# A change to a kernel

A Trainium2 kernel in raw Bass. Each change is traced through the code before it is run; then its result is given, and at the end why.

## The inputs

The reference program's inputs, by name, type and shape:

~~~text
dense_ctx: float32 [1024, 16]
ids: int32 [1024, 24]
tbl_0: float32 [1000, 16]
tbl_1: float32 [125000, 16]
tbl_2: float32 [125000, 16]
tbl_3: float32 [1250, 16]
tbl_4: float32 [1000, 16]
tbl_5: float32 [12500, 16]
tbl_6: float32 [1250, 16]
tbl_7: float32 [12500, 16]
tbl_8: float32 [1000, 16]
tbl_9: float32 [1250, 16]
tbl_10: float32 [1000, 16]
tbl_11: float32 [1250, 16]
tbl_12: float32 [12500, 16]
tbl_13: float32 [1250, 16]
tbl_14: float32 [1000, 16]
tbl_15: float32 [1250, 16]
tbl_16: float32 [1250, 16]
tbl_17: float32 [12500, 16]
tbl_18: float32 [1000, 16]
tbl_19: float32 [125000, 16]
tbl_20: float32 [125000, 16]
tbl_21: float32 [125000, 16]
tbl_22: float32 [1250, 16]
tbl_23: float32 [125000, 16]
W_top1: float32 [208, 512]
b_top1: float32 [512]
W_top2: float32 [512, 256]
b_top2: float32 [256]
W_top3: float32 [256, 1]
L0_rec_W0: float32 [576, 64]
L0_rec_W1: float32 [1536, 64]
L0_rec_W2: float32 [1536, 64]
~~~

## The kernel

This version passes the check below.

~~~python
from contextlib import ExitStack
import numpy as np
import concourse.bass as bass
from concourse import mybir
F32 = mybir.dt.float32
BF16 = mybir.dt.bfloat16
I32 = mybir.dt.int32
ALU = mybir.AluOpType
ACT = mybir.ActivationFunctionType
AX_X = mybir.AxisListType.X
P = 128
B, F, D = 1024, 24, 16
H = 64
TILES = B // P
COLS = D * P
BLK = 512
HALF = 2 * BLK
PARTS = 3
FP = PARTS * F
N1 = 512
N2 = 256
JS = F // 2 + 1
J_CHUNK = P // F
L1_CHUNKS = -(-JS // J_CHUNK)
L1_ROWS = [F * min(J_CHUNK, JS - J_CHUNK * c) for c in range(L1_CHUNKS)]
COMMON_ROWS = J_CHUNK * F
FIELD_GROUPS, FIELDS = 3, 8
UNIT_GROUPS, UNITS = 4, 16
L2_CHUNKS = FIELD_GROUPS * UNIT_GROUPS
SEL_L1 = 0
SEL_COMMON = SEL_L1 + L1_CHUNKS * COMMON_ROWS
SEL_ROWS = SEL_COMMON + COMMON_ROWS
SEL_FIELDS = SEL_ROWS + FIELD_GROUPS * P
SEL_COLS = SEL_FIELDS + F
L2_ITEMS = [("L2", g, j, h) for h in range(2) for g in range(FIELD_GROUPS) for j in range(UNIT_GROUPS)]
L1_ITEMS = [("L1", c, 0, h) for h in range(2) for c in range(L1_CHUNKS)]
SETS = 2 * FIELD_GROUPS
LAG = 3
PAIR_BUFS = 6
PRO = len(L1_ITEMS)
class Plan:
    def __init__(self, l1_at=(), common_at=(), common_slot=(), side=(), split_at=None, place={}):
        self.side, self.split_at, self.common_at = dict(side), split_at, common_at
        rest = iter(L2_ITEMS)
        places = dict(zip(l1_at, L1_ITEMS))
        count = len(L2_ITEMS) + len(l1_at)
        self.items = [places[n] if n in places else next(rest) for n in range(count)]
        self.sets = [[n for n, w in enumerate(self.items) if w[0] == "L2" and (w[3], w[1]) == (k // 3, k % 3)]
                     for k in range(SETS)]
        self.l1_last = [max((n for n, w in enumerate(self.items) if w[0] == "L1" and w[3] == h), default=None)
                        for h in range(2)]
        uses = [(max(0, ns[0] - 1), k % 2, ("rows", k)) for k, ns in enumerate(self.sets)]
        uses += [(at, slot, ("common", h)) for h, (at, slot) in enumerate(zip(common_at, common_slot))]
        for n in l1_at:
            live = sum(ns[0] <= n for ns in self.sets) - 1
            uses.append((max(n - 1, common_at[self.items[n][3]]), (live + 1) % 2, ("item", n)))
        self.spreads = sorted(uses, key=lambda use: use[0])
        self.uses = [use for _, _, use in self.spreads]
        self.slots = {use: slot for _, slot, use in self.spreads}
        self.before = {}
        last = {}
        for use in self.uses:
            self.before[use] = last.get(self.slots[use])
            last[self.slots[use]] = use
    def source(self, n):
        return ("item", n) if self.items[n][0] == "L1" else ("rows", 3 * self.items[n][3] + self.items[n][1])
SIDE = {1: ("xt", 0), 3: ("xt", 1), 6: ("x2t", 0), 9: ("x2t", 1), 11: ("gram", 0), 13: ("gram", 1),
        15: ("gram", 2), 17: ("gram", 3), 19: ("z3", 0), 21: ("x0t", 0)}
SIDE_FIRST = {9: ("xt", 0), 11: ("xt", 1), 22: ("x0t", 0)}
SIDE_LAST = {n: s for n, s in SIDE.items() if s[0] != "xt"}
MIDDLE = Plan((11, 14, 16, 21, 23, 27), (5, 8), (0, 1), SIDE, 0)
FIRST = Plan((18, 20, 22, 24, 26, 27), (13, 16), (0, 1), SIDE_FIRST, 8)
FINAL = Plan(side=SIDE_LAST)
PER_STEP = len(MIDDLE.items)
assert FIRST.items[-LAG:] == MIDDLE.items[-LAG:] and PER_STEP % PAIR_BUFS == 0 and PRO % PAIR_BUFS == 0
SUM_AT = 4
EARLY = 18
PRO_USES = [("common", 0), 0, 1, 2, ("common", 1), 3, 4, 5]
TAIL_ROUNDS = [("x2t", 0), ("x2t", 1)] + [("gram", r) for r in range(4)] + [("z3", 0)]
MLP_COLS = [(0, BLK), (BLK, B - P - BLK), (B - P, P)]
MLP_M = [N1 // P, N2 // P, 1]
MLP_OUTS = [(layer, g, m) for layer, g in ((0, 0), (0, 1), (1, 0), (0, 2), (1, 1), (2, 0), (1, 2), (2, 1), (2, 2))
            for m in range(MLP_M[layer])]
GK = 4
GROUPS = P // 8
NC = L2_CHUNKS + 1
def build_tower(nc, ids, tables, w0a, w0b, w1, w2, wt1a, wt1b, bt1, wt2, bt2, wt3, dense_t, sel_in,
                mask_in, ident_in, out):
    with ExitStack() as ctx:
        def sb(name, shape, dt=F32):
            return ctx.enter_context(nc.sbuf_tensor(name, shape, dt))
        def sem(name):
            return ctx.enter_context(nc.semaphore(name))
        sel = sb("sel", [FP, SEL_COLS], BF16)
        mask = sb("mask", [P, 8])
        ident = sb("ident", [P, P])
        ident_b = sb("ident_b", [P, P], BF16)
        w0_a = sb("w0_a", [COMMON_ROWS, L1_CHUNKS, H])
        w0_b = sb("w0_b", [COMMON_ROWS, L1_CHUNKS, H])
        w0 = sb("w0", [COMMON_ROWS, L1_CHUNKS, H])
        w1_sb = sb("w1_sb", [P, L2_CHUNKS, H])
        w2_sb = sb("w2_sb", [P, L2_CHUNKS, H])
        wt1a_sb = sb("wt1a_sb", [P, N1])
        wt1b_sb = sb("wt1b_sb", [H + D, N1])
        wt2_sb = sb("wt2_sb", [P, N1 // P, N2])
        wt3_sb = sb("wt3_sb", [P, N2 // P])
        bt1_sb = sb("bt1_sb", [P, N1 // P])
        bt2_sb = sb("bt2_sb", [P, N2 // P])
        ids_sb = sb("ids_sb", [P, TILES, F], I32)
        emb = [sb(f"emb{s}", [P, F * D]) for s in range(2)]
        rest = sb("rest", [P, F * D])
        parts = sb("parts", [P, D, FP], BF16)
        x0parts = [sb(f"x0parts{s}", [FP, COLS], BF16) for s in range(2)]
        common = sb("common", [COMMON_ROWS, COLS])
        x1 = sb("x1", [P, 2, BLK])
        units = [sb(f"units{s}", [P, UNIT_GROUPS, COLS]) for s in range(2)]
        pairs = [sb(f"pairs{s}", [P, HALF]) for s in range(PAIR_BUFS)]
        x2 = sb("x2", [P, 2, BLK])
        x2t = sb("x2t", [P, GROUPS, H])
        x0diag = sb("x0diag", [P, GROUPS, 2, 8, NC])
        gram = sb("gram", [P, NC, P])
        z23 = sb("z23", [P, B])
        z1 = sb("z1", [P, 2 * TILES, BLK // D])
        zin_b = sb("zin_b", [H + D, B])
        h2 = sb("h2", [P, N2 // P, B])
        y = sb("y", [1, B])
        def h1(m):
            return units[0][:, m, 0:B]
        def h2_rows(m):
            return h2[:, m, :]
        def bank(n):
            return spread[n // 2 % 2][:, n % 2 * BLK:(n % 2 + 1) * BLK]
        x1_dram = [nc.dram_tensor(f"x1_dram{h}", (H, HALF), F32).ap() for h in range(2)]
        spread = [ctx.enter_context(nc.psum_tensor(f"spread{s}", [P, HALF], F32)) for s in range(2)]
        acc2 = ctx.enter_context(nc.psum_tensor("acc2", [P, 2, BLK], F32))
        acc1 = ctx.enter_context(nc.psum_tensor("acc1", [P, BLK], F32))
        misc = ctx.enter_context(nc.psum_tensor("misc", [P, BLK], F32))
        def xt_bank(tile, r):
            return (acc1 if r and isinstance(tile, int) and tile == 0 else misc)[0:FP, :].bitcast(BF16)
        const_in = sem("const_in")
        mlp_in = sem("mlp_in")
        ids_in = sem("ids_in")
        const_done = sem("const_done")
        gathered = [sem(f"gathered{s}") for s in range(2)]
        early_in = sem("early_in")
        late_in = sem("late_in")
        early_split = sem("early_split")
        split_step = sem("split_step")
        misc_ready = sem("misc_ready")
        misc_free = sem("misc_free")
        spread_ready = sem("spread_ready")
        common_done = sem("common_done")
        x1_stored = sem("x1_stored")
        units_in = [[[sem(f"units_in{s}_{h}_{j}") for j in range(UNIT_GROUPS)] for h in range(2)] for s in range(2)]
        pairs_done = sem("pairs_done")
        main_done = sem("main_done")
        x1_done = sem("x1_done")
        z1_done = sem("z1_done")
        x2_done = sem("x2_done")
        z1_copied = sem("z1_copied")
        mlp_ready = sem("mlp_ready")
        mlp_done = sem("mlp_done")
        stored = sem("stored")
        def item(i, n):
            return PRO + PER_STEP * i + n
        def plan(i):
            return MIDDLE if not isinstance(i, int) else FIRST if i == 0 else FINAL if i == TILES - 1 else MIDDLE
        def spread_number(i, use):
            return (2 + PRO) + len(MIDDLE.uses) * i + plan(i).uses.index(use)
        def spread_slot(i, use):
            return plan(i).slots[use]
        def rounds(i):
            return 2 if isinstance(i, int) and i == 0 else 2 + len(SIDE_FIRST) + len(SIDE) * (i - 1)
        def last_transpose(i):
            return list(plan(i).side.values()).index(("xt", 1))
        def has_next(i):
            return not (isinstance(i, int) and i == TILES - 1)
        def has_last(i):
            return not (isinstance(i, int) and i == 0)
        def x1_bank(tile, h):
            return misc if isinstance(tile, int) and tile == 0 and h == 1 else acc1
        def after(eng, s, value):
            if not (isinstance(value, int) and value <= 0):
                eng.wait_ge(s, value)
        def cols(h, half):
            return slice((2 * h + half) * BLK, (2 * h + half + 1) * BLK)
        def group_cols(t, k):
            return t[:, k * P:(k + 1) * P]
        def steps(eng, body):
            body(0, 0)
            with eng.Fori(0, (TILES - 2) // 2) as turn:
                body(turn * 2 + 1, 1)
                body(turn * 2 + 2, 0)
            body(TILES - 1, 1)
        def pro_source(n):
            return (spread[1], acc2.rearrange("p a c -> p (a c)"), spread[0], acc2.rearrange("p a c -> p (a c)"),
                    spread[0], spread[1])[n]
        def split_fields(eng, par, lo, hi, done, base):
            src = emb[par][:, :].rearrange("p (f d) -> p d f", f=F)[:, :, lo:hi]
            r = rest[:, :].rearrange("p (d f) -> p d f", f=F)[:, :, lo:hi]
            part = [parts[:, :, k * F + lo:k * F + hi] for k in range(PARTS)]
            eng.tensor_copy(part[0], src).then_inc(done, 1)
            eng.wait_ge(done, base + 1)
            eng.tensor_tensor(r, src, part[0], ALU.subtract).then_inc(done, 1)
            eng.wait_ge(done, base + 2)
            eng.tensor_copy(part[1], r).then_inc(done, 1)
            eng.wait_ge(done, base + 3)
            eng.tensor_tensor(part[2], r, part[1], ALU.subtract).then_inc(done, 1)
        def split(eng, t, par):
            eng.wait_ge(gathered[par], (t - par) * (8 * F) + par * (16 * F))
            eng.wait_ge(common_done, 2 * t)
            split_fields(eng, par, 0, F, split_step, 4 * t)
        block = ctx.enter_context(nc.Block())
        @block.sync
        def _(sp):
            sp.dma_start(ids_sb[:, :, :], ids.rearrange("(t p) f -> p t f", p=P)).then_inc(ids_in, 16)
            for dst, src in ((sel, sel_in), (ident, ident_in), (mask, mask_in), (w0_a, w0a), (w0_b, w0b),
                             (w1_sb, w1), (w2_sb, w2)):
                sp.dma_start(dst[:], src).then_inc(const_in, 16)
            for dst, src in ((wt1a_sb[:, :], wt1a), (wt1b_sb[:, :], wt1b), (wt2_sb[:, :, :], wt2), (wt3_sb[:, :], wt3),
                             (bt1_sb[:, :], bt1), (bt2_sb[:, :], bt2), (zin_b[H:H + D, :], dense_t)):
                sp.dma_start(dst, src).then_inc(mlp_in, 16)
            def spread_units(t, slot, h):
                sp.wait_ge(x1_done, 2 * t + h + 1)
                for half in range(2):
                    sp.dma_start(x1_dram[h][:, half * BLK:(half + 1) * BLK], x1[half * H:(half + 1) * H, h, :])\
                        .then_inc(x1_stored, 16)
                sp.wait_ge(x1_stored, 64 * t + 32 * (h + 1))
                for j in range(UNIT_GROUPS):
                    if t >= 2:
                        last = MIDDLE.items.index(("L2", FIELD_GROUPS - 1, j, h))
                        sp.wait_ge(pairs_done, item(t - 2, last) + 1)
                    rows = x1_dram[h][j * UNITS:(j + 1) * UNITS, :].rearrange("v (u c) -> v u c", u=1)
                    sp.dma_start(units[slot][:, j, h * HALF:(h + 1) * HALF], rows.to_broadcast([UNITS, FIELDS, HALF]))\
                        .then_inc(units_in[slot][h][j], 16)
            for t in range(TILES):
                for h in range(2):
                    spread_units(t, t % 2, h)
            sp.wait_ge(mlp_done, len(MLP_OUTS))
            sp.dma_start(out.rearrange("b o -> o b"), y[:, :]).then_inc(stored, 16)
            sp.wait_ge(stored, 16)
        @block.gpsimd
        def _(pool):
            def gather(t):
                e3 = emb[t % 2][:, :].rearrange("p (f d) -> p f d", f=F)
                if t >= 2:
                    pool.wait_ge(split_step, 4 * (t - 1))
                for f in range(F):
                    pool.indirect_dma_start(
                        out=e3[:, f, :], out_offset=None, in_=tables[f],
                        in_offset=bass.IndirectOffsetOnAxis(ap=ids_sb[:, t, f:f + 1], axis=0),
                    ).then_inc(gathered[t % 2] if t else early_in if f < EARLY else late_in, 16)
            pool.wait_ge(ids_in, 16)
            for t in range(TILES):
                gather(t)
        @block.vector
        def _(dve):
            dve.wait_ge(const_in, 16 * 7)
            dve.tensor_tensor(w0[:, :, :], w0_a[:, :, :], w0_b[:, :, :], ALU.add).then_inc(const_done, 1)
            for k in range(GROUPS):
                last = dve.tensor_copy(x0diag[:, k, :, :, L2_CHUNKS],
                                       mask[:, :].rearrange("p (a b) -> p a b", a=1).to_broadcast([P, 2, 8]))
            last.then_inc(const_done, 1)
            def product(number, what, source, slot, buf):
                layer, c, j, h = what
                rows = P if layer == "L2" else L1_ROWS[c]
                other = units[slot][:, j, :] if layer == "L2" else common
                after(dve, main_done, number - PAIR_BUFS + 1)
                dve.tensor_tensor(pairs[buf][0:rows, :], source[0:rows, :],
                                  other[0:rows, h * HALF:(h + 1) * HALF], ALU.mult).then_inc(pairs_done, 1)
            def sum_x1(tile, h):
                dve.tensor_reduce(z1[:, bass.ds(tile * 2 + h, 1), :].rearrange("p a (k r) -> p (a k) r", r=8),
                                  x1_bank(tile, h)[:, :].rearrange("p (k d r) -> p k r d", d=D, r=8),
                                  AX_X, ALU.add).then_inc(z1_done, 1)
            dve.wait_ge(early_in, EARLY * 16)
            split_fields(dve, 0, 0, EARLY, early_split, 0)
            dve.wait_ge(late_in, (F - EARLY) * 16)
            split_fields(dve, 0, EARLY, F, split_step, 0)
            for n, what in enumerate(L1_ITEMS):
                dve.wait_ge(common_done, what[3] + 1)
                dve.wait_ge(spread_ready, PRO_USES.index(n) + 1)
                product(n, what, pro_source(n), 0, n % PAIR_BUFS)
            dve.wait_ge(x1_done, 1)
            sum_x1(0, 0)
            def body(i, slot):
                z1_at = plan(i).l1_last[0] + LAG + 2 if has_next(i) else None
                for n, what in enumerate(plan(i).items):
                    layer, c, j, h = what
                    if n == plan(i).split_at:
                        split(dve, i + 1, 1 - slot)
                    if n == SUM_AT:
                        dve.wait_ge(x1_done, 2 * i + 2)
                        sum_x1(i, 1)
                    if n == z1_at:
                        dve.wait_ge(x1_done, 2 * (i + 1) + 1)
                        sum_x1(i + 1, 0)
                    if layer == "L1" and c == 0:
                        dve.wait_ge(common_done, 2 * (i + 1) + h + 1)
                    if layer == "L2" and c == 0:
                        dve.wait_ge(units_in[slot][h][j], (i - slot) * 8 + 16)
                    use = plan(i).source(n)
                    if layer == "L1" or j == 0:
                        dve.wait_ge(spread_ready, spread_number(i, use) + 1)
                    product(item(i, n), what, spread[spread_slot(i, use)], slot, n % PAIR_BUFS)
            steps(dve, body)
        @block.scalar
        def _(act):
            def copy(dst, src):
                return act.activation(dst, src, ACT.Copy)
            def take(number, what, slot, i):
                kind, r = what
                act.wait_ge(misc_ready, number + 1)
                if kind == "xt":
                    copy(x0parts[1 - slot][:, :].rearrange("p (k d r) -> p d k r", d=D, r=8)[:, r * 8:(r + 1) * 8],
                         xt_bank(i + 1, r).rearrange("p (d k r) -> p d k r", d=8, r=8)).then_inc(misc_free, 1)
                elif kind == "x0t":
                    x0 = misc[:, 0:GROUPS * F].rearrange("p (k e c) -> p k e c", k=GROUPS, e=2)
                    for b in range(8):
                        last = act.activation(x0diag[:, :, :, b, 0:L2_CHUNKS], x0, ACT.Copy, scale=mask[:, b:b + 1])
                    last.then_inc(misc_free, 1)
                elif kind == "x2t":
                    copy(x2t[:, r * 8:(r + 1) * 8, :].rearrange("p (e k) h -> p k e h", e=2),
                         misc[:, :].rearrange("p (k e h) -> p k e h", k=4, e=2)).then_inc(misc_free, 1)
                elif kind == "z3":
                    at = (i - 1) * P
                    act.wait_ge(misc_free, number)
                    copy(z23[0:H, bass.ds(at, P)], gram[0:H, L2_CHUNKS, :])
                    for b in range(2):
                        last = copy(z23[H:P, bass.ds(at + b * (P // 2), P // 2)], misc[b * H:(b + 1) * H, 0:P // 2])
                    last.then_inc(misc_free, 1)
                else:
                    copy(gram[:, :, r * GK * 8:(r + 1) * GK * 8],
                         misc[:, 0:GK * 8 * NC].rearrange("p (b c) -> p c b", c=NC)).then_inc(misc_free, 1)
            def take_common(number, buf, h):
                act.wait_ge(spread_ready, number + 1)
                copy(common[:, h * HALF:(h + 1) * HALF], spread[buf][0:COMMON_ROWS, :]).then_inc(common_done, 1)
            def take_x1(last_item, tile, h, bank):
                after(act, x1_stored, 64 * (tile - 1) + 32 * (h + 1))
                act.wait_ge(main_done, last_item + 1)
                copy(x1[:, h, :], bank[:, :]).then_inc(x1_done, 1)
            def take_x2(last_item, h):
                act.wait_ge(main_done, last_item + 1)
                copy(x2[:, h, :], acc2[:, h, :]).then_inc(x2_done, 1)
            act.wait_ge(const_in, 16 * 7)
            copy(ident_b[:, :], ident[:, :]).then_inc(const_done, 1)
            take(0, ("xt", 0), 1, -1)
            take(1, ("xt", 1), 1, -1)
            for h in range(2):
                take_common(PRO_USES.index(("common", h)), h, h)
            for h in range(2):
                take_x1(3 * h + 2, 0, h, x1_bank(0, h))
            def body(i, slot):
                side = plan(i).side
                if has_last(i):
                    take_x2(item(i, -1), 1)
                x2_at = plan(i).sets[FIELD_GROUPS - 1][-1]
                rnd = 0
                for n in range(len(plan(i).items) + LAG):
                    if n in side:
                        take(rounds(i) + rnd, side[n], slot, i)
                        rnd += 1
                    if has_next(i):
                        for h in range(2):
                            if n == plan(i).common_at[h]:
                                use = ("common", h)
                                take_common(spread_number(i, use), spread_slot(i, use), h)
                        for h in range(2):
                            if n == plan(i).l1_last[h] + LAG:
                                take_x1(item(i, plan(i).l1_last[h]), i + 1, h, acc1)
                    if n == x2_at + LAG:
                        take_x2(item(i, x2_at), 0)
            steps(act, body)
            act.wait_ge(z1_done, 2 * TILES)
            for half in range(2):
                copy(zin_b[0:H, :].rearrange("p (t e b) -> p e t b", e=2, b=BLK // D)[:, half],
                     z1[half * H:(half + 1) * H, :, :]).then_inc(z1_copied, 1)
            act.wait_ge(mlp_in, 16 * 7)
            take_x2(item(TILES - 1, len(L2_ITEMS) - 1), 1)
            base = rounds(TILES - 1) + len(SIDE_LAST)
            for o, (layer, g, m) in enumerate(MLP_OUTS):
                if o < len(TAIL_ROUNDS):
                    take(base + o, TAIL_ROUNDS[o], 0, TILES)
                at, n = MLP_COLS[g]
                act.wait_ge(mlp_ready, o + 1)
                if layer == 2:
                    for b in range(2):
                        last = copy(y[:, at + b * n // 2:at + (b + 1) * n // 2], bank(o)[b * H:b * H + 1, 0:n // 2])
                    last.then_inc(mlp_done, 1)
                else:
                    hidden, bias = ((h1, bt1_sb), (h2_rows, bt2_sb))[layer]
                    act.activation(hidden(m)[:, at:at + n], bank(o)[:, 0:n], ACT.Relu,
                                   bias=bias[:, m:m + 1]).then_inc(mlp_done, 1)
        @block.tensor
        def _(pe):
            def spread_x0(first, rows, src, h, dst):
                for half in range(2):
                    last = pe.matmul(dst[0:rows, half * BLK:(half + 1) * BLK], sel[:, first:first + rows],
                                     src[:, cols(h, half)], start=True, stop=True)
                last.then_inc(spread_ready, 1)
            def spread_item(what, x0_next, dst):
                _, c, _, h = what
                spread_x0(SEL_L1 + c * COMMON_ROWS, L1_ROWS[c], x0_next, h, dst)
            def contract(number, what, tile, buf):
                layer, c, j, h = what
                first, final = (c, j) == (0, 0), (c, j) == ((FIELD_GROUPS - 1, UNIT_GROUPS - 1) if layer == "L2"
                                                            else (L1_CHUNKS - 1, 0))
                if first and layer == "L2":
                    after(pe, x2_done, 2 * (tile - 1) + h + 1)
                if first and layer == "L1" and not (isinstance(tile, int) and tile == 0):
                    pe.wait_ge(z1_done, 2 * tile + h)
                pe.wait_ge(pairs_done, number + 1)
                for half in range(2):
                    rows = P if layer == "L2" else L1_ROWS[c]
                    w = w1_sb[:, c * UNIT_GROUPS + j, :] if layer == "L2" else w0[0:rows, c, :]
                    acc = acc2[:, h, :] if layer == "L2" else x1_bank(tile, h)
                    last = pe.matmul(acc[half * H:(half + 1) * H, :], w, pairs[buf][0:rows, half * BLK:(half + 1) * BLK],
                                     start=first, stop=final)
                last.then_inc(main_done, 1)
            def side_waits(number, what, i):
                after(pe, misc_free, number)
                if what[0] == "x2t":
                    pe.wait_ge(x2_done, 2 * i)
            def side_round(what, slot, i):
                kind, r = what
                if kind == "xt":
                    pe.wait_ge(split_step, 4 * (i + 1) + 4)
                    for d in range(8):
                        last = pe.transpose(xt_bank(i + 1, r)[:, d * P:(d + 1) * P], parts[:, r * 8 + d, :], ident_b[:, :])
                elif kind == "x0t":
                    for k in range(GROUPS):
                        last = pe.matmul(misc[:, k * F:(k + 1) * F], group_cols(x0parts[slot][:, :], k),
                                         sel[:, SEL_FIELDS:SEL_FIELDS + F], start=True, stop=True)
                elif kind == "x2t":
                    for k in range(4):
                        last = pe.transpose(misc[:, k * P:(k + 1) * P], group_cols(x2[:, r, :], k), ident[:, :])
                elif kind == "z3":
                    for c in range(L2_CHUNKS):
                        for b in range(2):
                            last = pe.matmul(misc[b * H:(b + 1) * H, 0:P // 2], w2_sb[:, c, :],
                                             gram[:, c, b * (P // 2):(b + 1) * (P // 2)],
                                             start=(c == 0), stop=(c == L2_CHUNKS - 1))
                else:
                    for k in range(GK):
                        for e in range(2):
                            last = pe.matmul(misc[e * H:(e + 1) * H, k * 8 * NC:(k + 1) * 8 * NC],
                                             x2t[:, r * GK + k, :], x0diag[:, r * GK + k, e, :, :],
                                             start=True, stop=True)
                last.then_inc(misc_ready, 1)
            pe.wait_ge(const_done, 3)
            pe.wait_ge(early_split, 4)
            side_round(("xt", 0), 1, -1)
            side_round(("xt", 1), 1, -1)
            pe.wait_ge(misc_free, 2)
            for use in PRO_USES:
                if use == ("common", 0):
                    spread_x0(SEL_COMMON, COMMON_ROWS, x0parts[0], 0, spread[0])
                elif use == ("common", 1):
                    pe.wait_ge(pairs_done, 1)
                    spread_x0(SEL_COMMON, COMMON_ROWS, x0parts[0], 1, spread[1])
                    contract(0, L1_ITEMS[0], 0, 0)
                else:
                    if use == 2:
                        pe.wait_ge(common_done, 1)
                    elif use in (3, 4):
                        pe.wait_ge(pairs_done, use - 1)
                    elif use == 5:
                        pe.wait_ge(common_done, 2)
                    spread_item(L1_ITEMS[use], x0parts[0], pro_source(use))
                    if use in (3, 4):
                        contract(use - 2, L1_ITEMS[use - 2], 0, use - 2)
            for n in range(LAG, PRO):
                contract(n, L1_ITEMS[n], 0, n)
            def body(i, slot):
                side = plan(i).side
                items = plan(i).items
                rnd = 0
                uses = plan(i).spreads
                for n, what in enumerate(items):
                    late = n in side and side[n][0] == "x2t"
                    if n in side:
                        if not has_last(i) and rnd == 0:
                            pe.wait_ge(z1_done, 2)
                        side_waits(rounds(i) + rnd, side[n], i)
                        if not late:
                            side_round(side[n], slot, i)
                    for place, buf, use in uses:
                        if place != n:
                            continue
                        earlier = plan(i).before[use]
                        if earlier is None:
                            pe.wait_ge(pairs_done, item(i, buf - 2) + 1)
                        elif earlier[0] == "item":
                            pe.wait_ge(pairs_done, item(i, earlier[1]) + 1)
                        elif earlier[0] == "rows":
                            pe.wait_ge(pairs_done, item(i, plan(i).sets[earlier[1]][-1]) + 1)
                        else:
                            pe.wait_ge(common_done, 2 + 2 * i + earlier[1] + 1)
                        if use[0] == "common":
                            if use[1] == 0:
                                pe.wait_ge(misc_free, rounds(i) + last_transpose(i) + 1)
                            spread_x0(SEL_COMMON, COMMON_ROWS, x0parts[1 - slot], use[1], spread[buf])
                        elif use[0] == "rows":
                            spread_x0(SEL_ROWS + use[1] % FIELD_GROUPS * P, P, x0parts[slot], use[1] // FIELD_GROUPS, spread[buf])
                        else:
                            spread_item(items[use[1]], x0parts[1 - slot], spread[buf])
                    if n >= LAG:
                        old = items[n - LAG]
                        contract(item(i, n - LAG), old, i if old[0] == "L2" else i + 1, (n - LAG) % PAIR_BUFS)
                    elif has_last(i):
                        contract(item(i, n - LAG), MIDDLE.items[n - LAG], i if MIDDLE.items[n - LAG][0] == "L1" else i - 1, (n - LAG) % PAIR_BUFS)
                    if late:
                        side_round(side[n], slot, i)
                    rnd += n in side
            steps(pe, body)
            count = len(L2_ITEMS)
            for n in range(count - LAG, count):
                contract(item(TILES - 1, n), L2_ITEMS[n], TILES - 1, n % PAIR_BUFS)
            base = rounds(TILES - 1) + len(SIDE_LAST)
            pe.wait_ge(mlp_in, 16 * 7)
            pe.wait_ge(z1_copied, 2)
            for o, (layer, g, m) in enumerate(MLP_OUTS):
                if o < len(TAIL_ROUNDS):
                    side_waits(base + o, TAIL_ROUNDS[o], TILES)
                    side_round(TAIL_ROUNDS[o], 0, TILES)
                at, n = MLP_COLS[g]
                if layer == 0 and g == 2:
                    pe.wait_ge(misc_free, base + len(TAIL_ROUNDS))
                after(pe, mlp_done, o - 3)
                if layer > 0:
                    pe.wait_ge(mlp_done, MLP_OUTS.index((layer - 1, g, MLP_M[layer - 1] - 1)) + 1)
                if layer == 0:
                    pe.matmul(bank(o)[:, 0:n], wt1b_sb[:, m * P:(m + 1) * P], zin_b[:, at:at + n],
                              start=True, stop=False)
                    last = pe.matmul(bank(o)[:, 0:n], wt1a_sb[:, m * P:(m + 1) * P], z23[:, at:at + n],
                                     start=False, stop=True)
                elif layer == 1:
                    for k in range(N1 // P):
                        last = pe.matmul(bank(o)[:, 0:n], wt2_sb[:, k, m * P:(m + 1) * P], h1(k)[:, at:at + n],
                                         start=(k == 0), stop=(k == N1 // P - 1))
                else:
                    for k in range(N2 // P):
                        for b in range(2):
                            last = pe.matmul(bank(o)[b * H:b * H + 1, 0:n // 2], wt3_sb[:, k:k + 1],
                                             h2[:, k, at + b * n // 2:at + (b + 1) * n // 2],
                                             start=(k == 0), stop=(k == N2 // P - 1))
                last.then_inc(mlp_ready, 1)
def selectors():
    sel = np.zeros((PARTS, F, SEL_COLS), mybir.dt.np(BF16))
    for c in range(L1_CHUNKS):
        for m in range(L1_ROWS[c]):
            sel[:, (m % F + J_CHUNK * c + m // F) % F, SEL_L1 + c * COMMON_ROWS + m] = 1
    for m in range(COMMON_ROWS):
        sel[:, m % F, SEL_COMMON + m] = 1
    for g in range(FIELD_GROUPS):
        for m in range(P):
            sel[:, g * FIELDS + m % FIELDS, SEL_ROWS + g * P + m] = 1
    for m in range(F):
        sel[:, 2 * (m % L2_CHUNKS) + m // L2_CHUNKS, SEL_FIELDS + m] = 1
    return sel.reshape(FP, SEL_COLS)
def layer1_rows(w):
    w = w.reshape(F, F, H)
    a = np.zeros((L1_CHUNKS, J_CHUNK, F, H), w.dtype)
    b = np.zeros((L1_CHUNKS, J_CHUNK, F, H), w.dtype)
    for j in range(JS):
        for f in range(F):
            g = (f + j) % F
            a[j // J_CHUNK, j % J_CHUNK, f] = w[f, g]
            if 0 < j < F // 2:
                b[j // J_CHUNK, j % J_CHUNK, f] = w[g, f]
    return [np.ascontiguousarray(x.reshape(L1_CHUNKS, COMMON_ROWS, H).transpose(1, 0, 2)) for x in (a, b)]
def layer2_rows(w):
    w = w.reshape(FIELD_GROUPS, FIELDS, UNIT_GROUPS, UNITS, H)
    return w.transpose(3, 1, 0, 2, 4).reshape(P, L2_CHUNKS, H)
def kernel(**inputs):
    import concourse.bacc as bacc
    from concourse.bass_utils import run_bass_kernel_spmd
    x = {k: np.asarray(v) for k, v in inputs.items()}
    w0a, w0b = layer1_rows(x["L0_rec_W0"])
    wt1 = x["W_top1"]
    group = np.arange(P)[:, None] % 8 == np.arange(8)[None, :]
    arrays = {
        "ids": x["ids"],
        "w0a": w0a,
        "w0b": w0b,
        "w1": layer2_rows(x["L0_rec_W1"]),
        "w2": x["L0_rec_W2"].reshape(L2_CHUNKS, P, H).transpose(1, 0, 2),
        "wt1a": wt1[H:3 * H],
        "wt1b": np.concatenate([wt1[0:H], wt1[3 * H:]]),
        "bt1": x["b_top1"].reshape(N1 // P, P).T,
        "wt2": x["W_top2"].reshape(N1 // P, P, N2).transpose(1, 0, 2),
        "bt2": x["b_top2"].reshape(N2 // P, P).T,
        "wt3": x["W_top3"].reshape(N2 // P, P).T,
        "dense_t": x["dense_ctx"].T,
        "sel": selectors(),
        "mask": group.astype(np.float32),
        "ident": np.eye(P, dtype=np.float32),
    }
    for f in range(F):
        arrays[f"tbl_{f}"] = x[f"tbl_{f}"]
    arrays = {k: np.ascontiguousarray(v) for k, v in arrays.items()}
    nc = bacc.Bacc("TRN2", target_bir_lowering=False, num_devices=1)
    ap = {k: nc.dram_tensor(f"in_{k}", v.shape, mybir.dt.from_np(v.dtype), kind="ExternalInput").ap()
          for k, v in arrays.items()}
    out = nc.dram_tensor("out_y", (B, 1), F32, kind="ExternalOutput").ap()
    build_tower(nc, ap["ids"], [ap[f"tbl_{f}"] for f in range(F)], ap["w0a"], ap["w0b"], ap["w1"],
                ap["w2"], ap["wt1a"], ap["wt1b"], ap["bt1"], ap["wt2"], ap["bt2"], ap["wt3"], ap["dense_t"],
                ap["sel"], ap["mask"], ap["ident"], out)
    got = run_bass_kernel_spmd(nc, [{f"in_{k}": v for k, v in arrays.items()}], core_ids=[0])
    return got.results[0]["out_y"]
~~~

## The check

Each version is built for the chip and then run in the instruction-level simulator with its race detector on. The run must end, and the outputs must be finite and agree with the reference within bounds. A version can fail by a data race, a semaphore race, a deadlock, NaN or inf, wrong values, a read of memory that it has not written, or a refusal by the build. The simulator fills memory that was never written with NaN and refuses most reads of bytes that still belong to an earlier tile.

## Change 1, to the kernel above

~~~diff
--- before.py
+++ after.py
@@ -22,8 +22,8 @@
 JS = F // 2 + 1
 J_CHUNK = P // F
 L1_CHUNKS = -(-JS // J_CHUNK)
-L1_ROWS = [F * min(J_CHUNK, JS - J_CHUNK * c) for c in range(L1_CHUNKS)]
 COMMON_ROWS = J_CHUNK * F
+X0_ROWS = F + L1_CHUNKS * J_CHUNK - 1
 FIELD_GROUPS, FIELDS = 3, 8
 UNIT_GROUPS, UNITS = 4, 16
 L2_CHUNKS = FIELD_GROUPS * UNIT_GROUPS
@@ -39,8 +39,8 @@
 PAIR_BUFS = 6
 PRO = len(L1_ITEMS)
 class Plan:
-    def __init__(self, l1_at=(), common_at=(), common_slot=(), side=(), split_at=None, place={}):
-        self.side, self.split_at, self.common_at = dict(side), split_at, common_at
+    def __init__(self, l1_at=(), common_at=(), common_slot=(), side=(), splits={}):
+        self.side, self.splits, self.common_at = dict(side), splits, common_at
         rest = iter(L2_ITEMS)
         places = dict(zip(l1_at, L1_ITEMS))
         count = len(L2_ITEMS) + len(l1_at)
@@ -51,9 +51,6 @@
                         for h in range(2)]
         uses = [(max(0, ns[0] - 1), k % 2, ("rows", k)) for k, ns in enumerate(self.sets)]
         uses += [(at, slot, ("common", h)) for h, (at, slot) in enumerate(zip(common_at, common_slot))]
-        for n in l1_at:
-            live = sum(ns[0] <= n for ns in self.sets) - 1
-            uses.append((max(n - 1, common_at[self.items[n][3]]), (live + 1) % 2, ("item", n)))
         self.spreads = sorted(uses, key=lambda use: use[0])
         self.uses = [use for _, _, use in self.spreads]
         self.slots = {use: slot for _, slot, use in self.spreads}
@@ -63,13 +60,15 @@
             self.before[use] = last.get(self.slots[use])
             last[self.slots[use]] = use
     def source(self, n):
-        return ("item", n) if self.items[n][0] == "L1" else ("rows", 3 * self.items[n][3] + self.items[n][1])
-SIDE = {1: ("xt", 0), 3: ("xt", 1), 6: ("x2t", 0), 9: ("x2t", 1), 11: ("gram", 0), 13: ("gram", 1),
-        15: ("gram", 2), 17: ("gram", 3), 19: ("z3", 0), 21: ("x0t", 0)}
-SIDE_FIRST = {9: ("xt", 0), 11: ("xt", 1), 22: ("x0t", 0)}
+        return ("rows", 3 * self.items[n][3] + self.items[n][1])
+SIDE = {0: ("xt", 0), 2: ("xt", 1), 5: ("x2t", 0), 7: ("x2t", 1), 9: ("gram", 0), 11: ("gram", 1),
+        13: ("gram", 2), 15: ("gram", 3), 17: ("z3", 0), 21: ("x0t", 0)}
+SIDE_FIRST = {9: ("xt", 0), 11: ("xt", 1), 23: ("x0t", 0)}
 SIDE_LAST = {n: s for n, s in SIDE.items() if s[0] != "xt"}
-MIDDLE = Plan((11, 14, 16, 21, 23, 27), (5, 8), (0, 1), SIDE, 0)
-FIRST = Plan((18, 20, 22, 24, 26, 27), (13, 16), (0, 1), SIDE_FIRST, 8)
+L1_AT = (14, 16, 18, 22, 24, 26)
+MIDDLE = Plan(L1_AT, (4, 8), (0, 1), SIDE, {20: 2})
+FIRST = Plan((19, 21, 22, 24, 25, 26), (12, 15), (1, 0), SIDE_FIRST, {8: 1, 25: 2})
+BEFORE_LAST = Plan(L1_AT, (4, 8), (0, 1), SIDE)
 FINAL = Plan(side=SIDE_LAST)
 PER_STEP = len(MIDDLE.items)
 assert FIRST.items[-LAG:] == MIDDLE.items[-LAG:] and PER_STEP % PAIR_BUFS == 0 and PRO % PAIR_BUFS == 0
@@ -113,6 +112,7 @@
         x0parts = [sb(f"x0parts{s}", [FP, COLS], BF16) for s in range(2)]
         common = sb("common", [COMMON_ROWS, COLS])
         x1 = sb("x1", [P, 2, BLK])
+        turned = [sb(f"turned{c}", [COMMON_ROWS, HALF]) for c in range(L1_CHUNKS)]
         units = [sb(f"units{s}", [P, UNIT_GROUPS, COLS]) for s in range(2)]
         pairs = [sb(f"pairs{s}", [P, HALF]) for s in range(PAIR_BUFS)]
         x2 = sb("x2", [P, 2, BLK])
@@ -130,6 +130,7 @@
             return h2[:, m, :]
         def bank(n):
             return spread[n // 2 % 2][:, n % 2 * BLK:(n % 2 + 1) * BLK]
+        x0_dram = [nc.dram_tensor(f"x0_dram{h}", (X0_ROWS, HALF), F32).ap() for h in range(2)]
         x1_dram = [nc.dram_tensor(f"x1_dram{h}", (H, HALF), F32).ap() for h in range(2)]
         spread = [ctx.enter_context(nc.psum_tensor(f"spread{s}", [P, HALF], F32)) for s in range(2)]
         acc2 = ctx.enter_context(nc.psum_tensor("acc2", [P, 2, BLK], F32))
@@ -150,6 +151,8 @@
         misc_free = sem("misc_free")
         spread_ready = sem("spread_ready")
         common_done = sem("common_done")
+        x0_stored = [sem(f"x0_stored{h}") for h in range(2)]
+        turned_in = [sem(f"turned_in{c}") for c in range(L1_CHUNKS)]
         x1_stored = sem("x1_stored")
         units_in = [[[sem(f"units_in{s}_{h}_{j}") for j in range(UNIT_GROUPS)] for h in range(2)] for s in range(2)]
         pairs_done = sem("pairs_done")
@@ -164,7 +167,9 @@
         def item(i, n):
             return PRO + PER_STEP * i + n
         def plan(i):
-            return MIDDLE if not isinstance(i, int) else FIRST if i == 0 else FINAL if i == TILES - 1 else MIDDLE
+            if not isinstance(i, int):
+                return MIDDLE
+            return {0: FIRST, TILES - 2: BEFORE_LAST, TILES - 1: FINAL}.get(i, MIDDLE)
         def spread_number(i, use):
             return (2 + PRO) + len(MIDDLE.uses) * i + plan(i).uses.index(use)
         def spread_slot(i, use):
@@ -188,9 +193,11 @@
             return t[:, k * P:(k + 1) * P]
         def steps(eng, body):
             body(0, 0)
-            with eng.Fori(0, (TILES - 2) // 2) as turn:
+            with eng.Fori(0, (TILES - 4) // 2) as turn:
                 body(turn * 2 + 1, 1)
                 body(turn * 2 + 2, 0)
+            body(TILES - 3, 1)
+            body(TILES - 2, 0)
             body(TILES - 1, 1)
         def pro_source(n):
             return (spread[1], acc2.rearrange("p a c -> p (a c)"), spread[0], acc2.rearrange("p a c -> p (a c)"),
@@ -233,7 +240,9 @@
                     rows = x1_dram[h][j * UNITS:(j + 1) * UNITS, :].rearrange("v (u c) -> v u c", u=1)
                     sp.dma_start(units[slot][:, j, h * HALF:(h + 1) * HALF], rows.to_broadcast([UNITS, FIELDS, HALF]))\
                         .then_inc(units_in[slot][h][j], 16)
-            for t in range(TILES):
+            for h in range(2):
+                spread_units(0, 0, h)
+            for t in range(1, TILES):
                 for h in range(2):
                     spread_units(t, t % 2, h)
             sp.wait_ge(mlp_done, len(MLP_OUTS))
@@ -263,7 +272,7 @@
             last.then_inc(const_done, 1)
             def product(number, what, source, slot, buf):
                 layer, c, j, h = what
-                rows = P if layer == "L2" else L1_ROWS[c]
+                rows = P if layer == "L2" else COMMON_ROWS
                 other = units[slot][:, j, :] if layer == "L2" else common
                 after(dve, main_done, number - PAIR_BUFS + 1)
                 dve.tensor_tensor(pairs[buf][0:rows, :], source[0:rows, :],
@@ -286,8 +295,9 @@
                 z1_at = plan(i).l1_last[0] + LAG + 2 if has_next(i) else None
                 for n, what in enumerate(plan(i).items):
                     layer, c, j, h = what
-                    if n == plan(i).split_at:
-                        split(dve, i + 1, 1 - slot)
+                    if n in plan(i).splits:
+                        ahead = plan(i).splits[n]
+                        split(dve, i + ahead, (slot + ahead) % 2)
                     if n == SUM_AT:
                         dve.wait_ge(x1_done, 2 * i + 2)
                         sum_x1(i, 1)
@@ -298,8 +308,12 @@
                         dve.wait_ge(common_done, 2 * (i + 1) + h + 1)
                     if layer == "L2" and c == 0:
                         dve.wait_ge(units_in[slot][h][j], (i - slot) * 8 + 16)
+                    if layer == "L1":
+                        dve.wait_ge(turned_in[c], 32 * i + 16 * (h + 1))
+                        product(item(i, n), what, turned[c], slot, n % PAIR_BUFS)
+                        continue
                     use = plan(i).source(n)
-                    if layer == "L1" or j == 0:
+                    if j == 0:
                         dve.wait_ge(spread_ready, spread_number(i, use) + 1)
                     product(item(i, n), what, spread[spread_slot(i, use)], slot, n % PAIR_BUFS)
             steps(dve, body)
@@ -334,6 +348,22 @@
             def take_common(number, buf, h):
                 act.wait_ge(spread_ready, number + 1)
                 copy(common[:, h * HALF:(h + 1) * HALF], spread[buf][0:COMMON_ROWS, :]).then_inc(common_done, 1)
+            def store_fields(i, h):
+                act.wait_ge(common_done, 2 * (i + 1) + h + 1)
+                for first, rows in ((0, F), (F, X0_ROWS - F)):
+                    act.dma_start(x0_dram[h][first:first + rows, :],
+                                  common[0:rows * J_CHUNK:J_CHUNK, h * HALF:(h + 1) * HALF]).then_inc(x0_stored[h], 16)
+            def turn_fields(i, h, c):
+                if c == 0:
+                    act.wait_ge(x0_stored[h], 32 * (i + 1))
+                if h == 1:
+                    act.wait_ge(pairs_done, item(i, plan(i).items.index(("L1", c, 0, 0))) + 1)
+                elif has_last(i):
+                    act.wait_ge(pairs_done, item(i - 1, MIDDLE.items.index(("L1", c, 0, 1))) + 1)
+                rows = x0_dram[h][c * J_CHUNK:c * J_CHUNK + F, :].rearrange("f (j x) -> f j x", j=1)
+                strides = [list(d) for d in rows.ap]
+                strides[1] = [HALF, J_CHUNK]
+                act.dma_start(turned[c][:, :], bass.AP(rows.tensor, rows.offset, strides)).then_inc(turned_in[c], 16)
             def take_x1(last_item, tile, h, bank):
                 after(act, x1_stored, 64 * (tile - 1) + 32 * (h + 1))
                 act.wait_ge(main_done, last_item + 1)
@@ -351,11 +381,11 @@
                 take_x1(3 * h + 2, 0, h, x1_bank(0, h))
             def body(i, slot):
                 side = plan(i).side
-                if has_last(i):
-                    take_x2(item(i, -1), 1)
                 x2_at = plan(i).sets[FIELD_GROUPS - 1][-1]
                 rnd = 0
                 for n in range(len(plan(i).items) + LAG):
+                    if n == 1 and has_last(i):
+                        take_x2(item(i, -1), 1)
                     if n in side:
                         take(rounds(i) + rnd, side[n], slot, i)
                         rnd += 1
@@ -364,6 +394,12 @@
                             if n == plan(i).common_at[h]:
                                 use = ("common", h)
                                 take_common(spread_number(i, use), spread_slot(i, use), h)
+                                store_fields(i, h)
+                        for c in range(L1_CHUNKS):
+                            if n == plan(i).common_at[0] + 3 + (c > 0):
+                                turn_fields(i, 0, c)
+                            if n == plan(i).items.index(("L1", c, 0, 0)) + 2:
+                                turn_fields(i, 1, c)
                         for h in range(2):
                             if n == plan(i).l1_last[h] + LAG:
                                 take_x1(item(i, plan(i).l1_last[h]), i + 1, h, acc1)
@@ -399,7 +435,7 @@
                 last.then_inc(spread_ready, 1)
             def spread_item(what, x0_next, dst):
                 _, c, _, h = what
-                spread_x0(SEL_L1 + c * COMMON_ROWS, L1_ROWS[c], x0_next, h, dst)
+                spread_x0(SEL_L1 + c * COMMON_ROWS, COMMON_ROWS, x0_next, h, dst)
             def contract(number, what, tile, buf):
                 layer, c, j, h = what
                 first, final = (c, j) == (0, 0), (c, j) == ((FIELD_GROUPS - 1, UNIT_GROUPS - 1) if layer == "L2"
@@ -410,7 +446,7 @@
                     pe.wait_ge(z1_done, 2 * tile + h)
                 pe.wait_ge(pairs_done, number + 1)
                 for half in range(2):
-                    rows = P if layer == "L2" else L1_ROWS[c]
+                    rows = P if layer == "L2" else COMMON_ROWS
                     w = w1_sb[:, c * UNIT_GROUPS + j, :] if layer == "L2" else w0[0:rows, c, :]
                     acc = acc2[:, h, :] if layer == "L2" else x1_bank(tile, h)
                     last = pe.matmul(acc[half * H:(half + 1) * H, :], w, pairs[buf][0:rows, half * BLK:(half + 1) * BLK],
@@ -489,8 +525,6 @@
                         earlier = plan(i).before[use]
                         if earlier is None:
                             pe.wait_ge(pairs_done, item(i, buf - 2) + 1)
-                        elif earlier[0] == "item":
-                            pe.wait_ge(pairs_done, item(i, earlier[1]) + 1)
                         elif earlier[0] == "rows":
                             pe.wait_ge(pairs_done, item(i, plan(i).sets[earlier[1]][-1]) + 1)
                         else:
@@ -499,10 +533,8 @@
                             if use[1] == 0:
                                 pe.wait_ge(misc_free, rounds(i) + last_transpose(i) + 1)
                             spread_x0(SEL_COMMON, COMMON_ROWS, x0parts[1 - slot], use[1], spread[buf])
-                        elif use[0] == "rows":
+                        else:
                             spread_x0(SEL_ROWS + use[1] % FIELD_GROUPS * P, P, x0parts[slot], use[1] // FIELD_GROUPS, spread[buf])
-                        else:
-                            spread_item(items[use[1]], x0parts[1 - slot], spread[buf])
                     if n >= LAG:
                         old = items[n - LAG]
                         contract(item(i, n - LAG), old, i if old[0] == "L2" else i + 1, (n - LAG) % PAIR_BUFS)
@@ -547,10 +579,10 @@
 def selectors():
     sel = np.zeros((PARTS, F, SEL_COLS), mybir.dt.np(BF16))
     for c in range(L1_CHUNKS):
-        for m in range(L1_ROWS[c]):
-            sel[:, (m % F + J_CHUNK * c + m // F) % F, SEL_L1 + c * COMMON_ROWS + m] = 1
+        for m in range(COMMON_ROWS):
+            sel[:, (m // J_CHUNK + J_CHUNK * c + m % J_CHUNK) % F, SEL_L1 + c * COMMON_ROWS + m] = 1
     for m in range(COMMON_ROWS):
-        sel[:, m % F, SEL_COMMON + m] = 1
+        sel[:, m // J_CHUNK, SEL_COMMON + m] = 1
     for g in range(FIELD_GROUPS):
         for m in range(P):
             sel[:, g * FIELDS + m % FIELDS, SEL_ROWS + g * P + m] = 1
@@ -559,14 +591,14 @@
     return sel.reshape(FP, SEL_COLS)
 def layer1_rows(w):
     w = w.reshape(F, F, H)
-    a = np.zeros((L1_CHUNKS, J_CHUNK, F, H), w.dtype)
-    b = np.zeros((L1_CHUNKS, J_CHUNK, F, H), w.dtype)
+    a = np.zeros((L1_CHUNKS, F, J_CHUNK, H), w.dtype)
+    b = np.zeros((L1_CHUNKS, F, J_CHUNK, H), w.dtype)
     for j in range(JS):
         for f in range(F):
             g = (f + j) % F
-            a[j // J_CHUNK, j % J_CHUNK, f] = w[f, g]
+            a[j // J_CHUNK, f, j % J_CHUNK] = w[f, g]
             if 0 < j < F // 2:
-                b[j // J_CHUNK, j % J_CHUNK, f] = w[g, f]
+                b[j // J_CHUNK, f, j % J_CHUNK] = w[g, f]
     return [np.ascontiguousarray(x.reshape(L1_CHUNKS, COMMON_ROWS, H).transpose(1, 0, 2)) for x in (a, b)]
 def layer2_rows(w):
     w = w.reshape(FIELD_GROUPS, FIELDS, UNIT_GROUPS, UNITS, H)
~~~

### Trace

1. The hunks, in order:
   - `L1_ROWS` goes and `X0_ROWS` comes.
   - `Plan` takes a `splits` dict and loses the ("item", n) spreads.
   - New `SIDE`, `SIDE_FIRST`, `L1_AT`, `MIDDLE`, `FIRST`, `BEFORE_LAST`.
   - New SBUF `turned[0..2]`, DRAM `x0_dram[h]`, semaphores `x0_stored[h]` and `turned_in[c]`.
   - `plan` and `steps` peel two more tiles out of the loop.
   - Sync splits tile 0 out of its loop.
   - Vector uses `splits`, and reads `turned[c]` for L1 items.
   - Scalar gains `store_fields` and `turn_fields`, and moves `take_x2` to n == 1.
   - Tensor drops the item spreads; L1 rows are always 120.
   - Selectors and L1 weights switch to field-major order.

2. Constants. J_CHUNK = 128 // 24 = 5, JS = 13, L1_CHUNKS = 3, COMMON_ROWS = 120, X0_ROWS = 24 + 15 - 1 = 38. `turn_fields` reads DRAM row 5c + f + j, at most 10 + 23 + 4 = 37, so it stays inside. Rows 24..37 come from `common[0:70:5]`, which is fields 0..13, so row r holds field r % 24.

3. Does the new row order agree everywhere? `common` row m is field m // 5. `turned[c]` row 5f + j holds field (f + 5c + j) % 24. The weight row is f * 5 + j, by `a[j // J_CHUNK, f, j % J_CHUNK]` and the reshape to 120 rows. The prologue selector names the same field. Rows for j = 13 and 14 carry zero weights and finite data. The values agree.

4. Space. `turned` adds 12,288 bytes per partition. The largest items are `units` 65,536, `pairs` 24,576, `x0diag` 13,312, `turned` 12,288, and `common`, `x0parts` and `h2` at 8,192 each. All buffers together add to about 200,500 bytes, under the roughly 208 KiB (212,992) that the Trainium skill, on its SBUF page, leaves usable. It fits.

5. Item tables. MIDDLE: L1 at 14, 16, 18, 22, 24, 26; L2 sets k0 = 0-3, k1 = 4-7, k2 = 8-11, k3 = 12, 13, 15, 17, k4 = 19, 20, 21, 23, k5 = 25, 27, 28, 29. FIRST: L1 at 19, 21, 22, 24, 25, 26; k3 = 12-15, k4 = 16, 17, 18, 20, k5 = 23, 27, 28, 29. The last three items agree in both, and 30 % 6 == 0, so the assert holds.

6. Spreads of MIDDLE, as (place, slot): rows0 (0,0), rows1 (3,1), c0 (4,0), rows2 (7,0), c1 (8,1), rows3 (11,1), rows4 (18,0), rows5 (24,1). The waits: c0 at n = 4 needs item 3; c1 at n = 8 needs item 7; rows4 at 18 needs item 11; rows5 at 24 needs item 17. Every target lies at or behind n. Both plans have 8 uses, so `spread_number` stays consistent.

7. Spreads of FIRST: rows0 (0,0), rows1 (3,1), rows2 (7,0), rows3 (11,1), c0 (12,1), c1 (15,0), rows4 (15,0), rows5 (22,1). With `common_slot` (1, 0), c0 goes to slot 1, where rows3 was placed one step before. Hence `before[("common", 0)] = ("rows", 3)`, and PE at n = 12 executes `pe.wait_ge(pairs_done, item(i, plan(i).sets[earlier[1]][-1]) + 1)` with sets[3][-1] = 15. item(0, 15) = 6 + 15 = 21, so it waits for `pairs_done` >= 22.

8. Can the vector engine reach product 21 while PE stands there? `after(dve, main_done, number - PAIR_BUFS + 1)` makes product 21 wait for `main_done` >= 16. Only `contract` increments `main_done`, once per item, in order. The prologue contracts numbers 0..5. In body(0, 0) the loop over `uses` precedes `if n >= LAG`; trips n = 3..11 contract items 0..8, numbers 6..14. On arrival at the n = 12 spread, `main_done` therefore tops out at 15.

9. The sixteenth increment is the contraction of item 9, number 15, which trip n = 12 issues after the spread. So PE holds for `pairs_done` 22, the vector engine holds product 21 for `main_done` 16, and `pairs_done` stops at 21. Could some other line free it? `pairs_done` is incremented only by `product`, and `main_done` only by `contract`. The instructions of one engine's stream pass their waits in order, so the contraction behind this wait cannot run first. In general, at trip n PE can wait for product n + 2 but not n + 3; here 15 = 12 + 3. The cycle closes on every schedule.

10. Does anything stop earlier, before trip 12? The split at n = 8 waits for tile 1's gathers, which the gpsimd stream issues behind `ids_in` alone, and for `common_done` 2, supplied by the prologue. Transposes at n = 9 and 11 wait for `split_step` 8, which that split gives. Rows3 at n = 11 needs item 7, which is behind it. None of the new DMAs is issued before c0 has been copied, so `x0_dram` and `turned` play no part.

11. New accesses later on, briefly. `turned[c]` is rewritten for h = 1 only after `pairs_done` for its h = 0 product. For tile 1, h = 0, the wait uses MIDDLE's index (22) while FIRST put that product at 24; however, `take_common` of tile 1 comes first on the scalar engine, behind a spread that waited for product 3 of tile 1, so the read is over. `store_fields` overwrites `x0_dram[h]` only after a later `common_done`, by which time the vector engine has waited for `turned_in`. The full counts of 32 for `x0_stored[h]` and 16 per turn fit the Trainium skill's DMA rule that only the full increment means the data landed. These close.

12. Peeling: the loop covers tiles 1..4 and tiles 5, 6, 7 are explicit. Splits for tiles 2..7 come from trip 25 of tile 0 and trip 20 of tiles 1..5; BEFORE_LAST has none. That count closes as well.

13. Forecast: data layout, space and the new buffers hold, but tile 0 places the first common spread in the slot that rows3 still occupies. PE is then expected to wait for item 15's product before contracting item 9, which that product needs. A hang in the first tile is certain on these lines and comes before any new DMA.

Verdict before the run: it deadlocks (chance of passing: 3 in 100).

### Result

The version deadlocked.

~~~text
DeadlockException: Deadlock detected!
simulate(): machine quiescent with 7 timeline(s) still parked — deadlock:
  Core 0: PE waits for DVE, DVE waits for PE.
  The program has branches, so an instruction said to be still to come may never run.
  Core 0: PE is stuck at I-2387 (EventSemaphore, just before kernel.py:433): pairs_done (Sem136) is 21 and must be >= 22. DVE I-941 (TensorTensor, kernel.py:278) would add 1, but DVE is stuck at it; 158 more instructions would add to it.
  Core 0: DVE is stuck at I-941 (TensorTensor, kernel.py:278): main_done (Sem137) is 15 and must be >= 16. PE I-2392 (Matmult, kernel.py:452) would add 1, but comes 4 instructions after I-2387, where PE is stuck; 164 more instructions would add to it.
  Core 0: SP is stuck at I-84 (DMACopy, kernel.py:233): x1_done (Sem138) is 2 and must be >= 3. ACT I-1731 (Activation, kernel.py:323) would add 1, but comes 23 instructions after I-1698, where ACT is stuck; 9 more instructions would add to it.
  Core 0: PL is stuck at I-541 (RegisterMove, just before kernel.py:258): split_step (Sem109) is 8 and must be >= 12. DVE I-970 (TensorCopy, kernel.py:209) would add 1, but comes 17 instructions after I-941, where DVE is stuck; 15 more instructions would add to it.
  Core 0: ACT is stuck at I-1698 (Activation, kernel.py:323): spread_ready (Sem112) is 12 and must be >= 13. PE I-2389 (Matmult, kernel.py:433) would add 1, but comes 2 instructions after I-2387, where PE is stuck; 41 more instructions would add to it.
~~~

## Trying a fix

Steps 7 to 9 found it: PE at line 433 needs `pairs_done` 22 and has 21, while DVE needs `main_done` 16 and has 15. Slots (0, 1) supply early release; keeping 1 for c1 also avoids its wait behind rows4's item 20 in slot 0.

~~~diff
--- before.py
+++ after.py
@@ -68,5 +68,5 @@
 L1_AT = (14, 16, 18, 22, 24, 26)
 MIDDLE = Plan(L1_AT, (4, 8), (0, 1), SIDE, {20: 2})
-FIRST = Plan((19, 21, 22, 24, 25, 26), (12, 15), (1, 0), SIDE_FIRST, {8: 1, 25: 2})
+FIRST = Plan((19, 21, 22, 24, 25, 26), (12, 15), (0, 1), SIDE_FIRST, {8: 1, 25: 2})
 BEFORE_LAST = Plan(L1_AT, (4, 8), (0, 1), SIDE)
 FINAL = Plan(side=SIDE_LAST)
~~~

Now c0 at 12 waits for item 11, and c1 at 15 for item 15, within n + 2. Rows4 at 15 waits for `common_done` 3, and rows5 at 22 for `common_done` 4; both copies precede those trips' needs. Uses remain eight and no space is added. The risk is a fault in the new DRAM turns, which never ran before, but their counts and reuse waits close on recount. Chance of passing: 88 in 100.

The patched version passed the check.

The run confirms that slots (0, 1) suffice with places 12 and 15 kept; the patched version was not run on a chip. The patch cures the fault and gives up only the (1, 0) assignment: the later splits and the turns through `x0_dram` stay. No run tested the c1 wait on item 20 alone, so that second cycle rests on the code.

## Why change 1 failed

The rule comes from the code: a spread at trip n may require the product of item n + 2 at the latest, since the contraction of item n - 3 stands behind it and there are six pair buffers.

The first kernel has the same wait lines. It was protected by `(13, 16), (0, 1)`, which put common 0 behind rows 2 (last item 11) and common 1 behind rows 3 (last item 15).

The failing table broke the rule twice. At place 15, common 1 shares slot 0 with rows 4 and follows it, so it needs item 20, past the limit of 17. The slots (0, 1) mend both places.

A chip would hang too: the waits cannot be satisfied in any timing, and the Trainium skill's page on debugging hangs lists unsatisfiable semaphore waits as a cause.

The trace in hindsight. The forecast was right, and steps 8 and 9, with the wait found in step 7, decided it.

Step 7 is false in "c1 (15,0), rows4 (15,0)". The rows uses enter the list first and the sort is stable, so rows4 precedes c1 at place 15. The trace thereby missed the second cycle, which the failing run did not reach, since PE stopped at trip 12. The patched version lacks it: rows4 is at 15 in slot 0 and c1 at 15 in slot 1, behind item 15.

The passing run shows no failure from the layout, space and DMA accesses that steps 2 to 4, 11 and 12 closed.

To carry over. When a schedule table moves a shared-slot write, work out the last reader of that slot's previous use. Then check that the products reachable before the write, given the contractions already issued and the number of pair buffers, include that reader.
